# A change to a kernel

A Trainium2 kernel in raw Bass. Each change is traced through the code before it is run; then its result is given, and at the end why.

## The inputs

From the reference program:

~~~python
kernel_name = 'mk_decoder_postln_d4_seqx_r8_c1f794'
~~~

The reference program's inputs, by name, type and shape:

~~~text
x: float32 [32, 64, 256]
ctx_2048: float32 [32, 64, 256]
L0_attn_Wq: float32 [256, 256]
L0_attn_bq: float32 [256]
L0_attn_Wk: float32 [128, 256]
L0_attn_bk: float32 [128]
L0_attn_Wv: float32 [128, 256]
L0_attn_bv: float32 [128]
L0_attn_Wo: float32 [256, 256]
L0_attn_bo: float32 [256]
L0_attn_rand_matrix: float32 [8, 16]
L0_xattn_w: float32 [256]
L0_xattn_u: float32 [256]
L0_ffn_gate_w: float32 [16, 256]
L0_ffn_w_gate_up: float32 [16, 256, 352]
L0_ffn_w_down: float32 [16, 176, 256]
L0_ffn_shared_gate_up: float32 [256, 704]
L0_ffn_shared_down: float32 [352, 256]
L1_attn_W_qkvz: float32 [256, 12288]
L1_attn_W_ba: float32 [256, 64]
L1_attn_conv_w: float32 [8192, 4]
L1_attn_dt_bias: float32 [32]
L1_attn_A_log: float32 [32]
L1_attn_norm_weight: float32 [128]
L1_attn_W_out: float32 [4096, 256]
L1_xattn_Wq: float32 [256, 256]
L1_xattn_Wk: float32 [256, 256]
L1_xattn_Wv: float32 [256, 256]
L1_ffn_w1: float32 [1024, 256]
L1_ffn_b1: float32 [1024]
L1_ffn_w2: float32 [256, 1024]
L1_ffn_b2: float32 [256]
L2_attn_Wq: float32 [256, 1024]
L2_attn_Wk: float32 [256, 1024]
L2_attn_Wv: float32 [256, 2048]
L2_attn_Wg: float32 [256, 2048]
L2_attn_Ws: float32 [256, 1024]
L2_attn_Wo: float32 [2048, 256]
L2_attn_g_norm_weight: float32 [128]
L2_xattn_decay: float32 []
L2_xattn_W_in: float32 [256, 256]
L2_xattn_b_in: float32 [256]
L2_xattn_W_out: float32 [256, 256]
L2_xattn_b_out: float32 [256]
L2_xattn_gamma: float32 [256]
L2_xattn_beta: float32 [256]
L2_ffn_gate_w: float32 [64, 256]
L2_ffn_gu_w: float32 [64, 128, 256]
L2_ffn_dp_w: float32 [64, 256, 64]
L2_ffn_sh_gate_w: float32 [64, 256]
L2_ffn_sh_up_w: float32 [64, 256]
L2_ffn_sh_down_w: float32 [256, 64]
L2_ffn_sh_gate1_w: float32 [1, 256]
L3_attn_Wq: float32 [256, 256]
L3_attn_bq: float32 [256]
L3_attn_Wk: float32 [256, 256]
L3_attn_bk: float32 [256]
L3_attn_Wv: float32 [256, 256]
L3_attn_bv: float32 [256]
L3_attn_Wo: float32 [256, 256]
L3_attn_bo: float32 [256]
L3_ffn_W_router: float32 [256, 8]
L3_ffn_We_gate: float32 [8, 256, 176]
L3_ffn_We_up: float32 [8, 256, 176]
L3_ffn_We_down: float32 [8, 176, 256]
L3_ffn_Ws_gate: float32 [256, 352]
L3_ffn_Ws_up: float32 [256, 352]
L3_ffn_Ws_down: float32 [352, 256]
~~~

## The kernel

This version passes the check below. Parts that the changes do not touch are left out, as marked.

~~~python
from contextlib import ExitStack
import numpy as np
import concourse.bass as bass
from concourse import mybir
P = 128
SEQ = 64
BATCH = 32
D = 256
NTOK = BATCH * SEQ
TILES = NTOK // P
KC = D // P
BLK = 512
# ... lines 13 to 18 left out
AX = mybir.AxisListType
EXPERTS = {"f0": 16, "f2": 64, "f3": 8}
class Stage:
    def __init__(self, nc, name):
        self.nc, self.name, self.ctx, self.sems = nc, name, ExitStack(), []
# ... lines 24 to 30 left out
                def _(sp):
                    for s in self.sems:
                        sp.sem_clear(s)
        return self.ctx.__exit__(*a)
    def sb(self, name, shape):
        return self.ctx.enter_context(self.nc.sbuf_tensor(f"{self.name}_{name}", list(shape), F32))
    def ps(self, name, shape):
        return self.ctx.enter_context(self.nc.psum_tensor(f"{self.name}_{name}", list(shape), F32))
    def sem(self, name):
        self.sems.append(self.ctx.enter_context(self.nc.semaphore(f"{self.name}_{name}")))
        return self.sems[-1]
class Count:
    def __init__(self, eng, sem, per=0, turn=0):
        self.eng, self.sem, self.per, self.turn, self.n = eng, sem, per, turn, 0
    def __call__(self, ins):
        self.n += 1
        ins.then_inc(self.sem, 1)
        self.eng.wait_ge(self.sem, self.turn * self.per + self.n if self.per else self.n)
    def end(self):
        assert not self.per or self.n == self.per, f"{self.sem}: {self.n} steps in a pass, not {self.per}"
def prime(eng, *sems):
    for s in sems:
        eng.sem_inc(s, 1)
# ... lines 54 to 56 left out
def rows(ap, n):
    p, m = ap.shape
    return ap.rearrange("p (o m) -> p o m", o=1).to_broadcast([p, n, m])
def cols(ap, m):
    p, n = ap.shape
    return ap.rearrange("p (n o) -> p n o", o=1).to_broadcast([p, n, m])
def dyn(i, n):
    return bass.ds(i * n, n)
# ... lines 65 to 67 left out
        def _(sp):
            for dst, src in pairs:
                sp.dma_start(dst, src).then_inc(sem, 16)
            sp.wait_ge(sem, 16 * len(pairs))
class Norm:
    def __init__(self, st, u=""):
# ... lines 74 to 103 left out
        dve_step = st.sem("step")
        x_ready, stored, turned, xT_stored = st.sem("x_ready"), st.sem("stored"), st.sem("turned"), st.sem("xT")
# ... lines 106 to 118 left out
            def _(pool):
                prime(pool, stored, stored)
                with pool.Fori(0, NBLK // 2) as i:
                    for u in range(2):
                        g = i * 2 + u
                        pool.wait_ge(x_ready, g + 1)
                        pool.tensor_copy(G.x_tok[:, dyn(g, TPB), :], N[u].s[:, :, :]).then_inc(stored, 1)
# ... lines 126 to 151 left out
    xt = st.sb("xt", [P, KC, P])
# ... lines 153 to 156 left out
        def _(act):
            with act.Fori(0, TILES) as t:
                act.wait_ge(made, t + 1)
                act.copy(xt[:, :, :], G.xT[:, :, dyn(t, P)]).then_inc(copied, 1)
        @block.tensor
        def _(pe):
            prime(pe, made)
            with pe.Fori(0, TILES) as t:
                pe.wait_ge(copied, t + 1)
                pe.wait_ge(taken, t + 1)
                for k in range(KC):
                    last = pe.matmul(pl[:, :], xt[:, k, :], gate[:, k, :], start=(k == 0), stop=(k == KC - 1))
                last.then_inc(made, 1)
        @block.vector
        def _(dve):
            prime(dve, taken)
            with dve.Fori(0, TILES) as t:
                dve.wait_ge(made, t + 2)
                dve.tensor_copy(logits[:, dyn(t, 1), :], pl[:, :].rearrange("p (o e) -> p o e", o=1)).then_inc(taken, 1)
# ... lines 176 to 189 left out
def route_l0(nc, G, st, logits, combine, before16, before4):
    E, NG, GS, TOP, KEEP, SCALE = 16, 4, 4, 4, 2, 16.0
    cmp, tie, rank = st.sb("cmp", [P, TILES * E * E]), st.sb("tie", [P, TILES * E * E]), st.sb("rank", [P, TILES * E])
    best, keep = st.sb("best", [P, TILES, NG]), st.sb("keep", [P, TILES, NG])
    prob, mx, total = st.sb("prob", [P, TILES, E]), st.sb("mx", [P, TILES]), st.sb("total", [P, TILES])
    chosen = st.sb("chosen", [P, TILES, E])
    dve_step, shifted, exped = st.sem("rstep"), st.sem("shifted"), st.sem("exped")
# ... lines 197 to 216 left out
        def _(act):
            act.wait_ge(shifted, 1)
            act.activation(prob[:, :, :], prob[:, :, :], ACT.Exp).then_inc(exped, 1)
def route_l3(nc, G, st, logits, combine, before8):
    E, TOP = 8, 2
    cmp, tie, rank = st.sb("cmp", [P, TILES * E * E]), st.sb("tie", [P, TILES * E * E]), st.sb("rank", [P, TILES * E])
    prob, mx, total = st.sb("prob", [P, TILES, E]), st.sb("mx", [P, TILES]), st.sb("total", [P, TILES])
    chosen = st.sb("chosen", [P, TILES, E])
    dve_step, shifted, exped = st.sem("rstep"), st.sem("shifted"), st.sem("exped")
# ... lines 226 to 239 left out
        def _(act):
            act.wait_ge(shifted, 1)
            act.activation(prob[:, :, :], prob[:, :, :], ACT.Exp).then_inc(exped, 1)
def route_l2(nc, G, st, logits, combine):
    E, TOP = 64, 8
    GONE = -3.0e38
    best, left, mask = st.sb("best", [P, TILES, TOP]), st.sb("left", [P, TILES, E]), st.sb("mask", [P, TILES, E])
    prob, total = st.sb("prob", [P, TILES, E]), st.sb("total", [P, TILES])
    dve_step, shifted, exped = st.sem("rstep"), st.sem("shifted"), st.sem("exped")
# ... lines 249 to 265 left out
        def _(act):
            act.wait_ge(shifted, 1)
            act.activation(prob[:, :, :], prob[:, :, :], ACT.Exp).then_inc(exped, 1)
            act.activation(combine[:, :, E:E + 1], logits[:, :, E:E + 1], ACT.Sigmoid).then_inc(exped, 1)
def gated_experts(nc, G, tag, d):
    W, WO = d[f"{tag}_in_w"], d[f"{tag}_out_w"]
    FT = W.shape[0]
    E1 = EXPERTS[tag] + 1
    EW = d[f"{tag}_gate"].shape[2]
    with Stage(nc, tag) as st:
        combT = st.sb("combT", [E1, NTOK])
        sem = st.sem("loaded")
        with Stage(nc, tag + "r") as rt:
# ... lines 279 to 297 left out
            turned, stored = rt.sem("turned"), rt.sem("stored")
            with nc.Block() as block:
                @block.tensor
                def _(pe):
                    for t in range(TILES):
                        pe.transpose(pT[0:E1, t // TPB, (t % TPB) * P:(t % TPB + 1) * P], combine[:, t, :],
                                     G.ident[:, :]).then_inc(turned, 1)
                @block.vector
                def _(dve):
                    for b in range(NBLK):
                        dve.wait_ge(turned, TPB * (b + 1))
                        dve.tensor_copy(combT[:, b * BLK:(b + 1) * BLK], pT[0:E1, b, :]).then_inc(stored, 1)
# ... lines 310 to 316 left out
        py = st.ps("py", [P, TPB, D])
# ... lines 318 to 415 left out
def random_feature_attention(nc, G, tag, d):
# ... lines 417 to 420 left out
    HQ, HK, HD, NF = 16, 8, 16, 8
    H, QK = HQ + HK, (HQ + HK) * HD
    with Stage(nc, tag) as st:
# ... lines 424 to 426 left out
        rmat, ones = st.sb("rmat", [P, HK * NF]), st.sb("ones", [1, P])
        xt = st.sb("xt", [P, KC, P])
# ... lines 429 to 534 left out
            def _(sp):
                sp.sem_inc(z["o_sent"], 1)
                with sp.Fori(0, TILES) as t:
                    sp.wait_ge(z["o_ready"], t + 2)
                    for s in range(2):
                        sp.dma_start(heads_first[dyn(t * 2 + s, 1)].rearrange("o h t e -> (o t) h e"),
                                     o[s * SEQ:(s + 1) * SEQ, :].rearrange("p (h e) -> p h e", e=HD)).then_inc(z["o_sent"], 16)
                sp.wait_ge(z["o_sent"], TILES * 32 + 1)
# ... lines 543 to 545 left out
            def _(act):
                with act.Fori(0, TILES) as t:
                    act.wait_ge(z["o_turned"], t + 1)
                    act.copy(o[:, :].rearrange("p (o e) -> p o e", o=1), G.y[:, dyn(t, 1), :]).then_inc(z["o_here"], 1)
                    act.wait_ge(z["o_turned"], t + 2)
                    act.copy(oT[:, :, :], pOT[:, :, :]).then_inc(z["ot_kept"], 1)
            @block.vector
            def _(dve):
                prime(dve, z["done"])
                with dve.Fori(0, TILES) as t:
                    dve.wait_ge(z["y_made"], t + 1)
                    dve.tensor_scalar(G.y[:, dyn(t, 1), :], pY[:, :].rearrange("p (o e) -> p o e", o=1), 1.0, None,
                                      ALU.mult).then_inc(z["done"], 1)
# ... lines 559 to 571 left out
def wkv(nc, G, tag, d):
    S1 = SEQ + 1
    NEG = -1e38
    with Stage(nc, tag) as st:
# ... lines 576 to 581 left out
        py = st.ps("py", [P, TILES, D])
        v_here, dve_step, half1, exp1 = st.sem("v_here"), st.sem("step"), st.sem("half1"), st.sem("exp1")
        half2, exp2, made, turned, v_used = st.sem("half2"), st.sem("exp2"), st.sem("made"), st.sem("turned"), st.sem("v_used")
# ... lines 585 to 591 left out
            def _(sp):
                for c in range(KC):
                    if c:
                        sp.wait_ge(v_used, c)
                    sp.dma_start(vT[:, :], d["ctxT"][:, c, :]).then_inc(v_here, 16)
# ... lines 597 to 644 left out
            def _(pe):
                for c in range(KC):
                    pe.wait_ge(made, c + 1)
                    for t in range(TILES):
                        ins = pe.transpose(py[:, t, c * P:(c + 1) * P], yT[:, c, t * P:(t + 1) * P], G.ident[:, :])
                        if t % TPB == TPB - 1:
                            ins.then_inc(turned, 1)
def ternary_ffn(nc, G, tag, d):
    FF = 1024
    FT = FF // P
    with Stage(nc, tag) as st:
        w1, w2 = st.sb("w1", [P, KC * FF]), st.sb("w2", [P, FT * D])
        q1, q2 = st.sb("q1", [P, KC, FF]), st.sb("q2", [P, FT, D])
        b1, b2, ones = st.sb("b1", [P, FT]), st.sb("b2", [1, D]), st.sb("ones", [1, P])
# ... lines 659 to 663 left out
        py, psum = st.ps("py", [P, TPB, D]), st.ps("psum", [P, 2])
# ... lines 665 to 684 left out
            def _(pe):
                pe.wait_ge(parted, 1)
                pe.matmul(psum[:, :], allp[:, :], part[:, :], start=True, stop=True).then_inc(summed, 1)
# ... lines 688 to 691 left out
        H = FT // 2
# ... lines 693 to 731 left out
def ema_summary(nc, G, tag, d):
    with Stage(nc, tag) as st:
        ctx = st.sb("ctx", [P, KC, NTOK])
        w_in, w_out = st.sb("w_in", [P, KC, D]), st.sb("w_out", [P, KC, D])
        b_in, b_out = st.sb("b_in", [P, KC]), st.sb("b_out", [1, D])
        gamma, beta, ones = st.sb("gamma", [P, D]), st.sb("beta", [P, D]), st.sb("ones", [P, SEQ])
# ... lines 738 to 747 left out
        load(nc, loads, st.sem("loaded"))
        dstep, kept, averaged, barred, b_ready = st.sem("dstep"), st.sem("kept"), st.sem("averaged"), st.sem("barred"), st.sem("b_ready")
        summed, s_ready, spread = st.sem("summed"), st.sem("s_ready"), st.sem("spread")
# ... lines 751 to 756 left out
                def _(act):
                    act.activation(keep[:, :], decay[:, :], ACT.Sigmoid).then_inc(kept, 1)
# ... lines 759 to 813 left out
            def _(act):
                with act.Fori(0, NBLK) as g:
                    norm_root(act, N, g)
# ... lines 817 to 823 left out
def mixer_layouts(a, i):
# ... lines 825 to 828 left out
    HD = 16
    half = lambda m: m.reshape(-1, 2, HD // 2, *m.shape[1:])[:, ::-1].reshape(m.shape)
# ... lines 831 to 835 left out
    pos = (np.arange(P) % SEQ).astype(np.float32)
# ... lines 837 to 849 left out
def rms_heads_attention(nc, G, tag, d):
    H, HD, EPS = 32, 8, 1e-6
    HC = H // KC
    with Stage(nc, tag) as st:
        qn, kn, ctxT = st.sb("qn", [P, KC, NTOK]), st.sb("kn", [P, KC, NTOK]), st.sb("ctxT", [P, KC, NTOK])
        wq, wk, wv = (st.sb(m, [P, KC, D]) for m in ("wq", "wk", "wv"))
        head_sum, of_head = st.sb("head_sum", [P, P]), st.sb("of_head", [P, HC])
# ... lines 857 to 905 left out
        prob = [st.sb(f"prob{c}", [P, HC, SEQ]) for c in range(KC)]
        vx, rec = st.sb("vx", [P, H, HD + 1]), st.sb("rec", [P, H])
        pS = [st.ps(f"pS{c}", [P, HC, SEQ]) for c in range(KC)]
        pV, pO = st.ps("pV", [P, D]), st.ps("pO", [P, H, HD + 1])
        copied, spread, v_made, scored, v_kept, exped, attended, done, ones_set, dstep = (st.sem(m) for m in (
            "copied", "spread", "v_made", "scored", "v_kept", "exped", "attended", "done", "ones_set", "dstep"))
        def tiles(eng, front, body):
            front(0)
            with eng.Fori(0, TILES - 1) as t:
                body(t, t + 1)
            body(TILES - 1, None)
        with nc.Block() as block:
# ... lines 918 to 923 left out
                def body(t, m):
                    act.wait_ge(attended, t + 1)
                    for c in range(KC):
                        act.wait_ge(scored, t * KC + c + 1)
                        act.activation(prob[c][:, :, :], pS[c][:, :, :], ACT.Exp, scale=HD ** -0.5).then_inc(exped, 1)
                    if m is not None:
                        take_tile(m)
# ... lines 931 to 937 left out
            def _(pool):
                with pool.Fori(0, TILES) as t:
                    spread_heads(pool, 1, t)
            @block.vector
            def _(dve):
# ... lines 943 to 945 left out
                def front(m):
                    spread_heads(dve, 0, m)
                    keep_v(m)
# ... lines 949 to 963 left out
            def _(pe):
                def values(m):
                    pe.wait_ge(copied, m + 1)
                    for k in range(KC):
                        last = pe.matmul(pV[:, :], ct[:, k, :], wv[:, k, :], start=(k == 0), stop=(k == KC - 1))
                    last.then_inc(v_made, 1)
                def scores(m):
# ... lines 971 to 977 left out
                def front(m):
                    values(m)
                    scores(m)
# ... lines 981 to 997 left out
def causal_attention(nc, G, tag, d):
    H, HD = 16, 16
    HC = H // KC
    SCALE = HD ** -0.5
    NAMES = ["wq", "wqr", "wk", "wkr"]
    with Stage(nc, tag) as st:
# ... lines 1004 to 1006 left out
        bv, bo, ones = st.sb("bv", [1, D]), st.sb("bo", [1, D]), st.sb("ones", [1, P])
        cos_t, sin_t = st.sb("cos", [P, SEQ]), st.sb("sin", [P, SEQ])
        of_head, hide = st.sb("of_head", [P, HC]), st.sb("hide", [P, SEQ])
# ... lines 1010 to 1043 left out
        qt, kt, xt, xs = (st.sb(m, [P, KC, P]) for m in ("qt", "kt", "xt", "xs"))
        kx = [[st.sb(f"kx{c}{s}", [P, HC, SEQ]) for s in range(2)] for c in range(KC)]
        S, E, ET = st.sb("S", [P, H, SEQ]), st.sb("E", [P, H, SEQ]), st.sb("ET", [P, H // 2, P])
        v, o, oT = st.sb("v", [P, 2, D]), st.sb("o", [P, D]), st.sb("oT", [P, KC, P])
        mx, den = st.sb("mx", [P, H]), st.sb("den", [P, H])
        pS, pV, pT = st.ps("pS", [P, H, SEQ]), st.ps("pV", [P, 2, D]), st.ps("pT", [P, H // 2, P])
        pO, last_bank = st.ps("pO", [P, 2 * BLK]), st.ps("pOT_Y", [P, 2, D])
# ... lines 1051 to 1055 left out
        def tiles(eng, front, body):
            front(0)
            with eng.Fori(0, TILES - 1) as t:
                body(t, t + 1)
            body(TILES - 1, None)
        with nc.Block() as block:
            @block.scalar
            def _(act):
                def take_tile(m):
# ... lines 1065 to 1068 left out
                    act.copy(xs[:, :, SEQ:P], G.xT[:, :, dyn(m * 2, SEQ)]).then_inc(z["copied"], 1)
                def keep_v(m):
                    act.wait_ge(z["v_made"], m + 1)
                    act.copy(v[:, :, :], pV[:, :, :]).then_inc(z["v_kept"], 1)
                def exp(m):
                    act.wait_ge(z["shifted"], m + 1)
                    act.activation(E[:, :, :], S[:, :, :], ACT.Exp).then_inc(z["exped"], 1)
                def front(m):
                    take_tile(m)
                    keep_v(m)
                    exp(m)
                def body(t, m):
                    act.wait_ge(z["turned"], t + 1)
                    act.copy(ET[:, :, :], pT[:, :, :]).then_inc(z["et_kept"], 1)
                    if m is not None:
                        take_tile(m)
                        act.wait_ge(z["attended"], t + 1)
                        keep_v(m)
                    act.wait_ge(z["o_turned"], t + 1)
                    act.copy(oT[:, :, :], pOT).then_inc(z["ot_kept"], 1)
                    act.wait_ge(z["y_made"], t + 1)
                    act.copy(G.y[:, dyn(t, 1), :], pY.rearrange("p (o e) -> p o e", o=1)).then_inc(z["done"], 1)
# ... lines 1091 to 1095 left out
            def _(pool):
                with pool.Fori(0, TILES) as t:
                    pool.wait_ge(z["copied"], t + 1)
                    pool.wait_ge(z["scored"], t + 1)
                    for c in range(KC):
                        for s in range(2):
                            pool.tensor_tensor(kx[c][s][:, :, :], rows(kt[:, c, s * SEQ:(s + 1) * SEQ], HC),
                                               cols(of_head[:, :], SEQ), ALU.mult).then_inc(z["spread"], 1)
            @block.vector
            def _(dve):
                def shift(m):
                    step = Count(dve, z["dstep"], 4, m)
                    dve.wait_ge(z["scored"], m + 2)
                    step(dve.scalar_tensor_tensor(S[:, :, :], pS[:, :, :], SCALE, rows(hide[:, :], H), ALU.mult, ALU.add))
                    step(dve.tensor_reduce(mx[:, :], S[:, :, :], AX.X, ALU.max))
                    dve.tensor_tensor(S[:, :, :], S[:, :, :], cols(mx[:, :], SEQ), ALU.subtract).then_inc(z["shifted"], 1)
                def body(t, m):
                    step = Count(dve, z["dstep"], 4, t)
                    step.n = 2
                    dve.wait_ge(z["exped"], t + 1)
# ... lines 1116 to 1118 left out
                    dve.wait_ge(z["attended"], t + 1)
                    for odd in range(2):
                        part = pO[:, odd * BLK:odd * BLK + H // 2 * HD].rearrange("p (h e) -> p h e", e=HD)
                        scale = cols(den[:, :].rearrange("p (h two) -> p h two", two=2)[:, :, odd], HD)
# ... lines 1123 to 1125 left out
                    if m is not None:
                        shift(m)
                tiles(dve, shift, body)
            @block.tensor
            def _(pe):
                def values(m):
                    pe.wait_ge(z["copied"], m + 1)
                    for j, src in enumerate((xt, xs)):
                        for k in range(KC):
                            pe.matmul(pV[:, j, :], src[:, k, :], w["wv"][:, k, :], start=(k == 0), stop=False)
                        last = pe.matmul(pV[:, j, :], ones[:, :], bv[:, :], start=False, stop=True)
                    last.then_inc(z["v_made"], 1)
                def scores(m):
                    pe.wait_ge(z["spread"], (m + 1) * 2 * KC)
                    for c in range(KC):
                        for s in range(2):
                            last = pe.matmul(pS[s * SEQ:(s + 1) * SEQ, c * HC:(c + 1) * HC, :],
                                             qt[:, c, s * SEQ:(s + 1) * SEQ], kx[c][s][:, :, :], start=True, stop=True)
                    last.then_inc(z["scored"], 1)
                def front(m):
                    values(m)
                    scores(m)
                def body(t, m):
                    pe.wait_ge(z["exped"], t + 1)
                    for hh in range(H // 2):
                        last = pe.transpose(pT[:, hh, :], E[:, 2 * hh:2 * hh + 2, :], G.ident[:, :])
                    last.then_inc(z["turned"], 1)
                    pe.wait_ge(z["v_kept"], t + 1)
                    pe.wait_ge(z["done"], t + 1)
                    if m is not None:
                        values(m)
                    hold(pe, G, z["et_kept"], t + 1, pO[:, 0:1])
                    for h in range(H):
                        for s in range(2):
                            r = slice((h % 2) * SEQ, (h % 2 + 1) * SEQ)
                            last = pe.matmul(pO_of(h)[s * SEQ:(s + 1) * SEQ, :], ET[r, h // 2, s * SEQ:(s + 1) * SEQ],
                                             v[r, int(h % 2 != s), h * HD:(h + 1) * HD], start=True, stop=True)
                    last.then_inc(z["attended"], 1)
                    if m is not None:
                        scores(m)
                    pe.wait_ge(z["o_ready"], t + 1)
                    for c in range(KC):
                        last = pe.transpose(pOT[:, c, :], o[:, c * P:(c + 1) * P], G.ident[:, :])
                    last.then_inc(z["o_turned"], 1)
                    pe.wait_ge(z["ot_kept"], t + 1)
                    for c in range(KC):
                        pe.matmul(pY, oT[:, c, :], w["wo"][:, c, :], start=(c == 0), stop=False)
                    pe.matmul(pY, ones[:, :], bo[:, :], start=False, stop=True).then_inc(z["y_made"], 1)
# ... lines 1174 to 1363 stand in the diff
    a["of_head8"] = block_ones(1, P, 16, rw=8)
    a["of_head16"] = block_ones(1, P, 8, rw=16)
    both = np.concatenate([i["L1_xattn_Wk"], i["L1_xattn_Wv"]], axis=0)
    a["x1_wq"], a["x1_wk"], a["x1_wv"] = (feature_major(w) for w in (i["L1_xattn_Wq"], both[0::2], both[1::2]))
    pair = np.arange(256).reshape(-1, 2)[:, ::-1].reshape(-1)
    wq, bq, wk, bk = (i[f"L3_attn_{m}"] for m in ("Wq", "bq", "Wk", "bk"))
    for n, w in (("wq", wq), ("wqr", wq[pair]), ("wk", wk), ("wkr", wk[pair]), ("wv", i["L3_attn_Wv"]), ("wo", i["L3_attn_Wo"])):
        a[f"a3_{n}"] = feature_major(w)
    a["a3_bias"] = np.ascontiguousarray(np.stack([column(b) for b in (bq, bq[pair], bk, bk[pair])], axis=1))
    a["a3_bv"], a["a3_bo"] = i["L3_attn_bv"].reshape(1, D), i["L3_attn_bo"].reshape(1, D)
    inv = np.float32(10000.0) ** (-np.arange(0, 16, 2, dtype=np.float32) / 16)
    ang = np.arange(SEQ, dtype=np.float32)[None, :] * inv.astype(np.float32)[(np.arange(P) % 16) // 2][:, None]
    sign = np.where(np.arange(P) % 2 == 0, -1.0, 1.0).astype(np.float32)[:, None]
# ... lines 1377 to 1386 stand in the diff
    PROBS = TPB * 2
    PASSES = HP * NBLK
    FRONT_STEPS, BACK_STEPS = 6, 2
    EPS = 1e-5
    CLAMP = 32.0
    with Stage(nc, tag) as st:
        w = st.sb("w", [P, KC, 3 * P + 4 * P])
        wo = st.sb("wo", [P, 2, D])
        tri, qmask, gain = st.sb("tri", [P, P]), st.sb("qmask", [P, P]), st.sb("gain", [P, DV])
        load(nc, [(tri[:, :], d["causal_T"]), (qmask[:, :], d["causal_T_scaled"]),
                  (gain[:, :], d["a2_gain"].to_broadcast([P, DV]))], st.sem("loaded"))
        xt = st.sb("xt", [P, KC, BLK])
        qT, kT, esT = st.sb("qT", [P, BLK]), st.sb("kT", [P, BLK]), st.sb("esT", [P, BLK])
        es = st.sb("es", [P, TPB, P])
        v, gate = st.sb("v", [P, TPB, 2 * DV]), st.sb("gate", [P, TPB, 2 * DV])
        A, B = st.sb("A", [P, PROBS, P]), st.sb("B", [P, PROBS, P])
        rz, ok = st.sb("rz", [P, PROBS, M]), st.sb("ok", [P, PROBS, M])
        pzT, top, stat = st.sb("pzT", [P, TPB, P]), st.sb("top", [P, PROBS]), st.sb("stat", [P, PROBS])
        o, sq, oT = st.sb("o", [P, PROBS, DV]), st.sb("sq", [P, PROBS, DV]), st.sb("oT", [P, PROBS, P])
        b0, b1, b2, b3 = (st.ps(f"b{j}", [P, BLK]) for j in range(4))
        w0, w1 = st.ps("w0", [P, 2 * BLK]), st.ps("w1", [P, 2 * BLK])
        names = ("w_here", "wo_here", "copied", "projected", "qk_kept", "clipped", "es_ready", "es_turned", "es_kept", "a_made",
                 "a_ready", "ok_made", "shifted", "exped", "pz_ready", "pz_turned", "pz_kept", "v_made", "v_kept", "g_made",
                 "gate_kept", "b_made", "b_ready", "o_made", "o_taken", "gated", "squared", "var_ready", "rooted", "o_ready",
                 "o_turned", "ot_kept", "y_made", "done", "y_zero", "front_step", "back_step")
        z = {m: st.sem(m) for m in names}
        w8 = lambda ap, n: ap.rearrange("p (j n) -> p j n", n=n)
        def passes(eng, front_only, body):
            front_only()
            with eng.Fori(0, PASSES - 1) as n:
                body(n, n + 1)
            body(PASSES - 1, None)
        with nc.Block() as block:
            @block.sync
            def _(sp):
                with sp.Fori(0, HP) as hp:
                    sp.wait_ge(z["g_made"], hp * NBLK + 1)
                    sp.dma_start(w[:, :, :], d["a2_w"][dyn(hp, 1)].rearrange("o p k n -> (o p) k n")).then_inc(z["w_here"], 16)
                    sp.wait_ge(z["y_made"], hp * NBLK + 1)
                    sp.dma_start(wo[:, :, :], d["a2_wo"][dyn(hp, 1)].rearrange("o p k n -> (o p) k n")).then_inc(z["wo_here"], 16)
            @block.scalar
            def _(act):
                prime(act, z["ot_kept"])
                def copy_x(m):
                    act.wait_ge(z["g_made"], m + 1)
                    act.copy(xt[:, :, :], G.xT[:, :, dyn(m % NBLK, BLK)]).then_inc(z["copied"], 1)
                def keep_projected(m):
                    act.wait_ge(z["projected"], m + 1)
                    act.copy(qT[:, :], b0[:, :])
                    act.copy(kT[:, :], b1[:, :]).then_inc(z["qk_kept"], 1)
                    act.wait_ge(z["clipped"], m + 1)
                    act.activation(esT[:, :], esT[:, :], ACT.Exp).then_inc(z["es_ready"], 1)
                    act.wait_ge(z["es_turned"], m + 1)
                    act.copy(es[:, :, :], w8(b3[:, :], P)).then_inc(z["es_kept"], 1)
                def exp_ok(m):
                    act.wait_ge(z["shifted"], m + 1)
                    act.activation(ok[:, :, :], ok[:, :, :], ACT.Exp).then_inc(z["exped"], 1)
                def keep_v(m):
                    act.wait_ge(z["v_made"], m + 1)
                    act.copy(v[:, :, :], w8(w0[:, :], 2 * DV)).then_inc(z["v_kept"], 1)
# ... lines 1447 to 1455 left out
                def body(n, m):
# ... lines 1457 to 1460 left out
                    act.copy(pzT[:, :, :], w8(b3[:, :], P)).then_inc(z["pz_kept"], 1)
# ... lines 1462 to 1472 left out
                    act.copy(oT[:, :, :], w8(w0[:, :], P)).then_inc(z["ot_kept"], 1)
# ... lines 1474 to 1477 left out
            def _(dve):
# ... lines 1479 to 1483 left out
                def mask_A(m):
                    dve.wait_ge(z["a_made"], m + 1)
                    dve.tensor_tensor(A[:, :, :], w8(w0[:, :], P), rows(qmask[:, :], PROBS), ALU.mult).then_inc(z["a_ready"], 1)
# ... lines 1487 to 1489 left out
                def shift_ok(m, step):
                    step(dve.tensor_tensor(ok[:, :, :], w8(b0[:, :], M), rz[:, :, :], ALU.mult))
                    step(dve.tensor_reduce(top[:, :], ok[:, :, :], AX.X, ALU.max))
                    dve.tensor_tensor(ok[:, :, :], ok[:, :, :], cols(top[:, :], M), ALU.subtract).then_inc(z["shifted"], 1)
# ... lines 1494 to 1538 left out
                    dve.tensor_tensor(y, y, w8(w1[:, :], D), ALU.add).then_inc(z["done"], 1)
# ... lines 1540 to 1636 left out
    cut = lambda m: np.transpose(W[m].reshape(KC, P, HP, -1), (2, 1, 0, 3))
# ... lines 1638 to 1644 left out
def delta_gates(nc, G, tag, d, g_all, b_all):
    NV = 32
    with Stage(nc, tag + "g") as st:
# ... lines 1648 to 1653 left out
        dstep, sized, exped, summed, logged, beta = (st.sem(m) for m in ("dstep", "sized", "exped", "summed", "logged", "beta"))
# ... lines 1655 to 1677 left out
            def _(act):
                act.wait_ge(sized, 1)
                act.activation(e[:, :, :], e[:, :, :], ACT.Exp, scale=-1.0)
                act.activation(a_log[:, :], a_log[:, :], ACT.Exp).then_inc(exped, 1)
                act.wait_ge(summed, 1)
                act.activation(ln[:, :, :], u[:, :, :], ACT.Ln).then_inc(logged, 1)
                act.activation(ba[:, :, 0:NV], ba[:, :, 0:NV], ACT.Sigmoid).then_inc(beta, 1)
def gated_delta(nc, G, tag, d):
# ... lines 1686 to 1690 left out
    EPS = 1e-6
    GROUPS, GP = 2, PROBS // 2
    FRONT_STEPS, BACK_STEPS = 10, 5
    with Stage(nc, tag) as st:
# ... lines 1695 to 1698 left out
        eye, upto, after = st.sb("eye", [P, SEQ]), st.sb("upto", [P, SEQ]), st.sb("after", [P, SEQ])
# ... lines 1700 to 1703 left out
        xt = st.sb("xt", [P, KC, BLK])
# ... lines 1705 to 1729 left out
        half = [slice(0, SEQ), slice(SEQ, P)]
# ... lines 1731 to 1736 left out
        with nc.Block() as block:
# ... lines 1738 to 1749 left out
            def _(pool):
                with pool.Fori(0, PASSES) as n:
                    pool.wait_ge(z["n_ready"], n + 1)
                    for l in range(1, LEVELS):
                        pool.tensor_tensor(C[:, l, :, :], N[:, :, :], rows(level[:, l, :], PROBS),
                                           ALU.mult).then_inc(z["c_ready"], 1)
            @block.scalar
            def _(act):
# ... lines 1758 to 1778 left out
                def keep_v(m):
                    act.wait_ge(z["rooted_qk"], m + 1)
                    act.wait_ge(z["v_turned"], m + 1)
                    for t in range(TPB):
                        last = act.activation(V[:, 2 * t:2 * t + 2, :], v3(w0[:, t * D:(t + 1) * D], DV), ACT.Copy,
                                              scale=rt[:, 0, TPB + t:TPB + t + 1])
# ... lines 1785 to 1827 left out
            def _(dve):
# ... lines 1829 to 1838 left out
                def convolve(m, step, pair, tap):
# ... lines 1840 to 1843 left out
                    for j in (2 * pair, 2 * pair + 1):
                        out = v3(conv[:, j, :], SEQ)
                        src, scale = pre[:, j, :, tap:tap + SEQ], cw[:, j, tap:tap + 1]
# ... lines 1847 to 1930 left out
                    dve.tensor_tensor(y, y, v3(w1[:, :], D), ALU.add).then_inc(z["done"], 1)
# ... lines 1932 to 2079 left out
    G = Globals()
    with Stage(nc, "g") as st:
        G.x_tok, G.y = st.sb("x_tok", [P, TILES, D]), st.sb("y", [P, TILES, D])
        G.xT = st.sb("xT", [P, KC, NTOK])
        G.ident, G.zero = st.sb("ident", [P, P]), st.sb("zero", [P, BLK])
# ... lines 2085 to 2095 left out
            def _(sp):
                sp.dma_start(out, G.x_tok[:, :, :]).then_inc(stored, 16)
                sp.wait_ge(stored, 16)
# ... lines 2099 to 2104 left out
def pack_experts(gate, up, down, owner):
    F = gate.shape[1]
    FT = -(-F // P)
    parts = []
# ... lines 2109 to 2115 left out
    return np.ascontiguousarray(np.concatenate(parts, axis=2)), np.ascontiguousarray(down)
# ... lines 2117 to 2165 left out
~~~

## The check

Each version is built for the chip and then run in the instruction-level simulator with its race detector on. The run must end, and the outputs must be finite and agree with the reference within bounds. A version can fail by a data race, a semaphore race, a deadlock, NaN or inf, wrong values, a read of memory that it has not written, or a refusal by the build. The simulator fills memory that was never written with NaN and refuses most reads of bytes that still belong to an earlier tile.

## Change 1, to the kernel above

~~~diff
--- before.py
+++ after.py
@@ -1174,190 +1174,162 @@
                 prime(pe, z["scored"])
                 tiles(pe, front, body)
 def feature_attention(nc, G, tag, d):
-    HD, H = 8, 8
+    HD, GR, QUADS, UNITS = 8, 4, 4, 8
+    WIDE = 32 + HD
     SCALE = HD ** -0.5
-    AUG = SEQ + H
-    WIDE = P + HD
     with Stage(nc, tag) as st:
         ctxT, ctx = st.sb("ctxT", [P, KC, NTOK]), st.sb("ctx", [P, TILES, D])
-        of_head, minus_head = st.sb("of_head", [P, H]), st.sb("minus_head", [AUG, H])
+        of_head, ones = st.sb("of_head", [P, GR]), st.sb("ones", [P, P])
+        sum_of = st.sb("sum_of", [P, GR, 32])
         load(nc, [(ctxT[:, :, :], d["ctxT"]), (ctx[:, :, :], d["ctx_tok"]), (of_head[:, :], d["x3_of_head"]),
-                  (minus_head[:, :], d["x3_minus_head"])], st.sem("loaded"))
-        xt, kmask = st.sb("xt", [P, D]), st.sb("kmask", [P, H, D])
-        kaug = [st.sb(f"kaug{s}", [AUG, D]) for s in range(2)]
-        qaug = [st.sb(f"qaug{s}", [AUG, H, D]) for s in range(2)]
-        vx = [[st.sb(f"vx{s}{c}", [P, H * WIDE]) for c in range(KC)] for s in range(2)]
-        mx = st.sb("mx", [P, 2 * KC, P])
-        prob = [[st.sb(f"prob{s}{c}", [P, H, D]) for c in range(KC)] for s in range(2)]
-        rec = [st.sb(f"rec{s}", [SEQ, D]) for s in range(2)]
-        pX, pS = st.ps("pX", [P, 4, D]), [st.ps(f"pS{u}", [P, 4, D]) for u in range(2)]
-        pM, pO = st.ps("pM", [P, 2 * KC, P]), st.ps("pO", [P, 2, D])
-        names = ["set_up", "x_here", "k_ready", "v_ready", "q_ready", "scored", "maxed", "m_turned", "aug_ready", "exped",
-                 "shifted", "attended", "done", "dstep", "k_masked"]
+                  (ones[:, :], d["all_ones"]), (sum_of[:, :, :], d["x3_sum_of"])], st.sem("loaded"))
+        minus = st.sb("minus", [P, P])
+        kmask = [st.sb(f"kmask{u}", [P, GR, D]) for u in range(2)]
+        xmask = [st.sb(f"xmask{u}", [P, GR, D]) for u in range(2)]
+        vz = [st.sb(f"vz{u}", [P, KC, GR * GR * WIDE]) for u in range(2)]
+        mx, neg = st.sb("mx", [P, KC, GR, GR]), st.sb("neg", [P, GR * D])
+        prob = [st.sb(f"prob{k}", [P, GR, 2, D]) for k in range(QUADS)]
+        rec = st.sb("rec", [P, D])
+        pX, pS = st.ps("pX", [P, 2, BLK]), st.ps("pS", [P, GR, BLK])
+        pO, pD = st.ps("pO", [P, BLK]), st.ps("pD", [P, BLK])
+        pM = pX[:, :, :].rearrange("p a b -> p (a b)")
+        names = ("set_up", "k_here", "x_masked", "v_ready", "scored", "maxed", "m_turned", "m_kept", "shifted", "exped",
+                 "attended", "inverted", "done")
         z = {m: st.sem(m) for m in names}
+        quad = [slice(32 * g, 32 * g + 32) for g in range(GR)]
+        units = [(c, half, pair) for c in range(KC) for half in range(2) for pair in range(2)]
+        parts = [(c, half) for c in range(KC) for half in range(2)]
         with nc.Block() as block:
             @block.vector
             def _(dve):
-                for s in range(2):
-                    dve.memset(kaug[s][SEQ:AUG, :], 1.0)
-                    for c in range(KC):
-                        dve.memset(vx[s][c][:, :], 0.0)
-                dve.memset(mx[:, :, :], 0.0).then_inc(z["set_up"], 1)
-                dve.wait_ge(z["set_up"], 1)
-                for s in range(2):
-                    for c in range(KC):
-                        v = vx[s][c][:, :].rearrange("p (h q) -> p h q", q=WIDE)
-                        dve.memset(v[:, :, SEQ:SEQ + HD], 1.0)
-        parts = [(j // 4, (j // 2) % 2, j % 2) for j in range(8)]
-        def tiles(eng, front, body):
-            front(0)
-            with eng.Fori(0, TILES - 1) as t:
-                body(t, t + 1)
-            body(TILES - 1, None)
+                for u in range(2):
+                    last = dve.memset(vz[u][:, :, :], 0.0)
+                last.then_inc(z["set_up"], 1)
+            @block.scalar
+            def _(act):
+                act.mul(minus[:, :], G.ident[:, :], -1.0).then_inc(z["set_up"], 1)
         with nc.Block() as block:
+            @block.sync
+            def _(sp):
+                for t in range(TILES):
+                    if t >= 2:
+                        sp.wait_ge(z["scored"], (t - 1) * UNITS)
+                    sp.dma_start(kmask[t % 2][:, :, :], d["x3_kmask"][t]).then_inc(z["k_here"], 16)
             @block.gpsimd
             def _(pool):
-                def values(m):
-                    for s in range(2):
-                        for c in range(KC):
-                            v = vx[s][c][:, :].rearrange("p (h q) -> p h q", q=WIDE)[:, :, 0:HD]
-                            src = ctxT[:, c, dyn(m * 2 + s, SEQ)].rearrange("p (h e) -> p h e", e=HD)
-                            pool.tensor_copy(v, src).then_inc(z["v_ready"], 1)
-                    pool.wait_ge(z["v_ready"], m * 4 + 4)
-                def queries(m):
-                    pool.wait_ge(z["x_here"], m + 1)
-                    for s in range(2):
-                        r = slice(s * SEQ, (s + 1) * SEQ)
-                        pool.tensor_tensor(qaug[s][0:SEQ, :, :], rows(xt[r, :], H), cols(of_head[r, :], D),
-                                           ALU.mult).then_inc(z["q_ready"], 1)
-                        pool.wait_ge(z["q_ready"], m * 2 + s + 1)
-                def front(m):
-                    values(m)
-                    queries(m)
-                def body(t, m):
-                    if m is None:
-                        return
-                    pool.wait_ge(z["shifted"], t * 8 + 8)
-                    queries(m)
-                    pool.wait_ge(z["attended"], t + 1)
-                    values(m)
-                tiles(pool, front, body)
+                for t in range(TILES):
+                    if t >= 2:
+                        pool.wait_ge(z["shifted"], (t - 1) * QUADS)
+                    pool.tensor_tensor(xmask[t % 2][:, :, :], rows(G.x_tok[:, t, :], GR), cols(of_head[:, :], D),
+                                       ALU.mult).then_inc(z["x_masked"], 1)
+                    if t >= 2:
+                        pool.wait_ge(z["attended"], (t - 1) * QUADS)
+                    for c in range(KC):
+                        dst = vz[t % 2][:, c, :].rearrange("p (g j q) -> p g j q", g=GR, q=WIDE)[:, :, :, 0:HD]
+                        src = ctxT[:, c, t * P:(t + 1) * P].rearrange("p (g j e) -> p g j e", g=GR, j=GR)
+                        pool.tensor_copy(dst, src).then_inc(z["v_ready"], 1)
             @block.scalar
             def _(act):
-                def take_x(m):
-                    act.copy(xt[:, :].rearrange("p (o m) -> p o m", o=1), G.x_tok[:, dyn(m, 1), :]).then_inc(z["x_here"], 1)
-                def take_keys(m):
-                    for s in range(2):
-                        act.copy(kaug[s][0:SEQ, :].rearrange("p (o m) -> p o m", o=1),
-                                 ctx[s * SEQ:(s + 1) * SEQ, dyn(m, 1), :]).then_inc(z["k_ready"], 1)
-                def front(m):
-                    take_x(m)
-                    take_keys(m)
-                def body(t, m):
-                    if m is not None:
-                        act.wait_ge(z["q_ready"], t * 2 + 2)
-                        act.wait_ge(z["scored"], t * 8 + 8)
-                        take_x(m)
-                    for j, (s, c, half) in enumerate(parts):
-                        act.wait_ge(z["shifted"], t * 8 + j + 1)
-                        act.activation(prob[s][c][:, half * 4:half * 4 + 4, :], pS[j % 2][:, :, :], ACT.Exp,
-                                       scale=SCALE).then_inc(z["exped"], 1)
-                    if m is not None:
-                        take_keys(m)
-                tiles(act, front, body)
+                def keep_maxima(t):
+                    act.wait_ge(z["m_turned"], t + 1)
+                    act.copy(neg[:, :], pM).then_inc(z["m_kept"], 1)
+                keep_maxima(0)
+                for t in range(TILES):
+                    for k in range(QUADS):
+                        act.wait_ge(z["shifted"], t * QUADS + k + 1)
+                        if t:
+                            act.wait_ge(z["attended"], (t - 1) * QUADS + k + 1)
+                        for pair in range(2):
+                            act.activation(prob[k][:, 2 * pair:2 * pair + 2, :, :],
+                                           pS[:, 2 * pair:2 * pair + 2, :].rearrange("p g (j m) -> p g j m", j=2), ACT.Exp,
+                                           scale=SCALE).then_inc(z["exped"], 1)
+                    if t < TILES - 1:
+                        keep_maxima(t + 1)
             @block.vector
             def _(dve):
-                prime(dve, z["done"])
-                def key_masks(m):
-                    dve.tensor_tensor(kmask[:, :, :], ctx[:, dyn(m, 1), :].to_broadcast([P, H, D]),
-                                      cols(of_head[:, :], D), ALU.mult).then_inc(z["k_masked"], 1)
-                def maxima(m):
-                    for j, (s, c, half) in enumerate(parts):
-                        dve.wait_ge(z["scored"], m * 8 + j + 1)
-                        dve.tensor_reduce(mx[:, j // 2, SEQ + half * 4:SEQ + half * 4 + 4], pX[:, :, :], AX.X,
-                                          ALU.max).then_inc(z["maxed"], 1)
-                    dve.wait_ge(z["m_turned"], m + 1)
-                    for s in range(2):
-                        turned = pM[SEQ:AUG, s * KC:(s + 1) * KC, :].rearrange("p c m -> p (c m)")
-                        dve.tensor_tensor(qaug[s][SEQ:AUG, :, :], rows(turned, H), cols(minus_head[SEQ:AUG, :], D),
-                                          ALU.mult).then_inc(z["aug_ready"], 1)
-                def body(t, m, following):
-                    if m is not None:
-                        maxima(m)
-                    if following is not None:
-                        key_masks(following)
-                    step = Count(dve, z["dstep"], 2, t)
-                    dve.wait_ge(z["attended"], t + 1)
-                    for s in range(2):
-                        step(dve.reciprocal(rec[s][:, :], pO[SEQ:P, s, :]))
-                    for s in range(2):
-                        last = dve.tensor_tensor(G.y[s * SEQ:(s + 1) * SEQ, dyn(t, 1), :],
-                                                 pO[0:SEQ, s:s + 1, :], rec[s][:, :].rearrange("p (o m) -> p o m", o=1),
-                                                 ALU.mult)
-                    last.then_inc(z["done"], 1)
-                    step.end()
-                key_masks(0)
+                def maxima(t):
+                    for i, (c, half, pair) in enumerate(units):
+                        dve.wait_ge(z["scored"], t * UNITS + i + 1)
+                        dve.tensor_reduce(mx[:, c, 2 * pair:2 * pair + 2, 2 * half:2 * half + 2],
+                                          pX[:, :, :].rearrange("p g (j n) -> p g j n", j=2), AX.X, ALU.max
+                                          ).then_inc(z["maxed"], 1)
                 maxima(0)
-                key_masks(1)
-                with dve.Fori(0, TILES - 2) as t:
-                    body(t, t + 1, t + 2)
-                body(TILES - 2, TILES - 1, None)
-                body(TILES - 1, None, None)
+                for t in range(TILES):
+                    if t < TILES - 1:
+                        maxima(t + 1)
+                    dve.wait_ge(z["attended"], (t + 1) * QUADS)
+                    dve.reciprocal(rec[:, :], pD[:, 0:D]).then_inc(z["inverted"], 1)
+                    dve.wait_ge(z["inverted"], t + 1)
+                    dve.tensor_tensor(G.y[:, t, :], pO[:, 0:D], rec[:, :], ALU.mult).then_inc(z["done"], 1)
             @block.tensor
             def _(pe):
-                def scores(m, j):
-                    s, c, half = parts[j]
-                    if j == 0:
-                        pe.wait_ge(z["x_here"], m + 1)
-                        pe.wait_ge(z["k_masked"], m + 1)
-                    else:
-                        pe.wait_ge(z["maxed"], m * 8 + j)
-                    r = slice(s * SEQ, (s + 1) * SEQ)
-                    for hh in range(2):
-                        h = half * 4 + hh * 2
-                        last = pe.matmul(pX[:, hh * 2:hh * 2 + 2, :], xt[r, c * P:(c + 1) * P],
-                                         kmask[r, h:h + 2, :], start=True, stop=True)
+                def scores(t, i):
+                    c, half, pair = units[i]
+                    if i == 0:
+                        pe.wait_ge(z["k_here"], 16 * (t + 1))
+                        if t:
+                            pe.wait_ge(z["m_kept"], t)
+                    if t or i:
+                        pe.wait_ge(z["maxed"], t * UNITS + i)
+                    for b in range(2):
+                        r = quad[2 * pair + b]
+                        last = pe.matmul(pX[:, b, :], G.x_tok[r, t, c * P:(c + 1) * P],
+                                         kmask[t % 2][r, 2 * half:2 * half + 2, :], start=True, stop=True)
                     last.then_inc(z["scored"], 1)
-                def turn_maxima(m):
-                    pe.wait_ge(z["maxed"], m * 8 + 8)
-                    for g in range(2 * KC):
-                        last = pe.transpose(pM[:, g, :], mx[:, g, :], G.ident[:, :])
+                def turn_maxima(t):
+                    pe.wait_ge(z["maxed"], (t + 1) * UNITS)
+                    for j in range(GR):
+                        for c in range(KC):
+                            for g in range(GR):
+                                last = pe.matmul(pM[quad[g], j * D + c * P:j * D + (c + 1) * P],
+                                                 mx[:, c, g, j:j + 1].to_broadcast([P, 32]), minus[:, :], start=True, stop=True)
                     last.then_inc(z["m_turned"], 1)
-                def shifted_scores(t, j):
-                    s, c, half = parts[j]
-                    if j == 0:
-                        pe.wait_ge(z["aug_ready"], t * 2 + 2)
-                        pe.wait_ge(z["q_ready"], t * 2 + 2)
-                        pe.wait_ge(z["k_ready"], t * 2 + 2)
-                    if j >= 2:
-                        pe.wait_ge(z["exped"], t * 8 + j - 1)
-                    for hh in range(2):
-                        h = half * 4 + hh * 2
-                        last = pe.matmul(pS[j % 2][:, hh * 2:hh * 2 + 2, :], kaug[s][:, c * P:(c + 1) * P],
-                                         qaug[s][:, h:h + 2, :], start=True, stop=True)
+                def shifted_scores(t, k):
+                    c, half = parts[k]
+                    if k == 0:
+                        pe.wait_ge(z["m_kept"], t + 1)
+                        pe.wait_ge(z["x_masked"], t + 1)
+                    if t or k:
+                        pe.wait_ge(z["exped"], 2 * (t * QUADS + k))
+                    for g in range(GR):
+                        pe.matmul(pS[:, g, :], ctx[quad[g], t, c * P:(c + 1) * P], xmask[t % 2][quad[g], 2 * half:2 * half + 2, :],
+                                  start=True, stop=False)
+                    for g in range(GR):
+                        last = pe.matmul(pS[:, g, :], ones[32 * g:32 * g + 1, :], neg[32 * g:32 * g + 1, half * BLK:(half + 1) * BLK],
+                                         start=False, stop=True)
                     last.then_inc(z["shifted"], 1)
-                def front(m):
-                    for j in range(8):
-                        scores(m, j)
-                    turn_maxima(m)
-                def body(t, m):
-                    for j in range(8):
-                        shifted_scores(t, j)
-                        if m is not None and j >= 1:
-                            scores(m, j - 1)
-                    if m is not None:
-                        scores(m, 7)
-                        turn_maxima(m)
-                    pe.wait_ge(z["exped"], t * 8 + 8)
-                    pe.wait_ge(z["v_ready"], t * 4 + 4)
-                    pe.wait_ge(z["done"], t + 1)
-                    for s in range(2):
-                        for c in range(KC):
-                            for h in range(H):
-                                last = pe.matmul(pO[:, s, :], vx[s][c][:, h * P:(h + 1) * P], prob[s][c][:, h, :],
-                                                 start=(c == 0 and h == 0), stop=(c == KC - 1 and h == H - 1))
+                def attend(t, k):
+                    c, half = parts[k]
+                    pe.wait_ge(z["exped"], 2 * (t * QUADS + k + 1))
+                    if k == 0:
+                        pe.wait_ge(z["v_ready"], (t + 1) * KC)
+                        if t:
+                            pe.wait_ge(z["done"], t)
+                    for out in (pO, pD):
+                        for b in range(2):
+                            j = 2 * half + b
+                            for g in range(GR):
+                                lhsT = sum_of[:, j, :] if out is pD else vz[t % 2][:, c, g * GR * WIDE + j * 32:g * GR * WIDE + j * 32 + 32]
+                                last = pe.matmul(out[quad[g], 0:D], lhsT, prob[k][:, g, b, :],
+                                                 start=(k == 0 and b == 0), stop=(k == QUADS - 1 and b == 1))
                     last.then_inc(z["attended"], 1)
-                tiles(pe, front, body)
+                pe.wait_ge(z["set_up"], 3)
+                for i in range(UNITS):
+                    scores(0, i)
+                turn_maxima(0)
+                for t in range(TILES):
+                    more = t < TILES - 1
+                    for k in range(QUADS):
+                        shifted_scores(t, k)
+                        if more:
+                            scores(t + 1, 2 * k)
+                        if k:
+                            attend(t, k - 1)
+                        if more:
+                            scores(t + 1, 2 * k + 1)
+                    if more:
+                        turn_maxima(t + 1)
+                    attend(t, QUADS - 1)
 MIXERS.update({"x1": rms_heads_attention, "a3": causal_attention, "x3": feature_attention})
 def more_layouts(a, i):
     a["head_sum8"] = block_ones(8)
@@ -1377,10 +1349,13 @@
     a["a3_cos"], a["a3_sin"] = np.cos(ang).astype(np.float32), (np.sin(ang) * sign).astype(np.float32)
     pos = np.arange(P) % SEQ
     a["hide_later"] = np.where(np.arange(SEQ)[None, :] > pos[:, None], -1e30, 0.0).astype(np.float32)
-    a["x3_of_head"] = (pos[:, None] // 8 == np.arange(8)[None, :]).astype(np.float32)
-    m = np.zeros((SEQ + 8, 8), np.float32)
-    m[SEQ:] = -np.eye(8, dtype=np.float32)
-    a["x3_minus_head"] = m
+    head = np.arange(P) % 32 // 8
+    a["x3_of_head"] = (head[:, None] == np.arange(4)[None, :]).astype(np.float32)
+    a["x3_sum_of"] = np.ascontiguousarray(np.broadcast_to(
+        (np.arange(32)[None, :] // 8 == np.arange(4)[:, None]).astype(np.float32), (P, 4, 32)))
+    spread = np.zeros((TILES, P, 4, D), np.float32)
+    spread[:, np.arange(P), head, :] = i["ctx_2048"].reshape(TILES, P, D)
+    a["x3_kmask"] = spread
 def slot_attention(nc, G, tag, d):
     H, DK, DV, M = 16, 64, 128, 64
     HP = H // 2
~~~

### Trace

1. Inventory, in diff order.
- Constants: GR=4, QUADS=4, UNITS=8, WIDE=40. `of_head` is [P,4]; `ones`, `sum_of` and `minus` are new.
- Buffers: `kmask`, `xmask` and `vz` ×2, `mx` [P,2,4,4], `neg` [P,1024], `prob` ×4, `rec`. PSUM: `pX` 2 banks, `pS` 4, `pO` 1, `pD` 1, with `pM` a view of `pX`.
- Semaphores: 13 names; `k_here`, `x_masked`, `m_kept` and `inverted` are new, `set_up` stays.
- Setup block: DVE zeroes `vz`, ACT writes `minus`, both raising `set_up`.
- Main block: SP loads `kmask`, Pool makes `xmask` and `vz`, ACT keeps maxima and exponentials, DVE does maxima and the final division, PE runs `scores`, `turn_maxima`, `shifted_scores` and `attend`.
- Layouts: `x3_of_head`, `x3_sum_of` and `x3_kmask` replace the old tables.

2. Space. PSUM is 2+4+1+1 = 8 banks, the same total as before (2+4+1+1). SBUF in this stage: ctxT 16 KiB, ctx 16, kmask 8, xmask 8, vz 10, prob 32, neg 4, small ones about 3, near 97 KiB. The globals printed add about 50.5 KiB. That leaves ample room.

3. Does `vz` select the right head? The write view puts head j of quadrant g at g\*160 + j\*40, 8 columns wide. The stationary slice starts at g\*160 + j\*32 and is 32 wide, so the values sit at relative columns 8j..8j+7. For j=0 the next block starts at 40, past 32; for j=3 the preceding block ends at relative -9. Only zeros surround the values, and they come from the setup memset. `sum_of[:, j, :]` has ones in the same columns, so `pD` matches `pO` row for row.

4. Maxima. Unit (c, half, pair) reads `pX` as [P,2,2,256] and writes `mx[:, c, 2pair.., 2half..]`, shape [P,2,2]. `turn_maxima` multiplies a broadcast column of `mx` by -I, giving -max along the free axis on 32 partitions of quadrant g, at j\*256 + c\*128. `neg[32g, half*512:...]` then holds j = 2half and 2half+1, the order of the moving operand in `shifted_scores`. Shapes and signs agree.

5. PSUM rules. In `shifted_scores` bank g gets only row tile g: `ctx[quad[g]]`, then `ones[32g]`. In `scores` bank b gets one row tile per unit, and the next unit waits on `maxed`. In `attend` four groups share a bank but lie in different quadrants. The Trainium skill's PSUM page makes the cleared region one bank by the written quadrants, so the starts at k=0, b=0 do not disturb each other.

6. Setup order, with counts. Which instructions raise `set_up`?
- DVE: `for u in range(2): last = dve.memset(vz[u]...)`, then `last.then_inc(z["set_up"], 1)` outside the loop. That is one increment for two memsets.
- ACT: `act.mul(minus...).then_inc(z["set_up"], 1)`. That is one more.
- The main block has no increment of `set_up` on SP, Pool, ACT, DVE or PE, and no `prime` call names it.
The total is 1 + 1 = 2.

7. Who waits on it? PE opens with `pe.wait_ge(z["set_up"], 3)`. Could a third increment be hidden? The function body is printed whole in the hunk, and `z` is local to it. `load` uses a separate semaphore, `loaded`. The stage's `sem_clear` can only lower a value. Each `then_inc` carries 1 and runs once, with no loop around it. The value stays 2 and PE never passes this wait.

8. Consequences by hand. PE issues no `scores(0, 0)`, so `scored` stays 0. DVE waits at `scored` >= 1 in `maxima(0)`. ACT waits at `m_turned` >= 1 in `keep_maxima(0)`. SP issues loads for t=0 and t=1, then waits at `scored` >= 8. Pool finishes t=0 and t=1, then waits at `shifted` >= 4. All five engines are stopped, and none can raise `set_up`.

9. Another suspicion: `k_here`. SP issues the loads for t=0 and t=1 with no wait between them, both adding 16 to one semaphore, while PE would wait for 16 at t=0. The Trainium skill's DMA page says two DMAs in flight on one semaphore can fill each other's count, so that wait could pass before tile 0 has landed. This is a real hazard, but the wait stands behind the `set_up` wait in PE's program and is never reached.

10. Remaining reuse, had PE run. `neg` is rewritten after ACT has seen `shifted` reach (t+1)\*4, so its readers are done. `pX` is reused for scores of t+1 only after `m_kept` >= t+1. `prob[k]` waits on the matching `attended` of the tile before. `kmask[t%2]` is reloaded after `scored` reaches (t-1)\*8, which covers every unit of tile t-2. `vz` waits on `attended` (t-1)\*4, covering tile t-2. `pO` and `pD` wait on `done` >= t. These orders hold.

11. Weighing. The stuck wait is certain on every schedule: a threshold of 3 against two increments, at the head of PE's stream. The shared DMA semaphore would be a semaphore race, but it lies behind that wait. The run should stop with every engine waiting, so a deadlock is forecast.

Verdict before the run: it deadlocks (chance of passing: 2 in 100).

### Result

The version deadlocked.

~~~text
DeadlockException: Deadlock detected!
simulate(): machine quiescent with 40 timeline(s) still parked — deadlock:
  core 0 I-9031: parked on SemWait { wait: SyncWait { sync_type: semaphore, id: 124, ant_name: Some("x3_scored"), wait_mode: sem_ge_imm, wait_value: Some(8), wait_reg: None }, receive_overhead_ns: 0 }
  core 0 I-9067: parked on SemWait { wait: SyncWait { sync_type: semaphore, id: 128, ant_name: Some("x3_shifted"), wait_mode: sem_ge_imm, wait_value: Some(4), wait_reg: None }, receive_overhead_ns: 35 }
  core 0 I-9139: parked on SemWait { wait: SyncWait { sync_type: semaphore, id: 126, ant_name: Some("x3_m_turned"), wait_mode: sem_ge_imm, wait_value: Some(1), wait_reg: None }, receive_overhead_ns: 8 }
[cut]
~~~

## Trying a fix

Steps 6 to 8 found it: the printed lines are SP parked on `x3_scored` 8, Pool on `x3_shifted` 4 and ACT on `x3_m_turned` 1; PE's line is cut. The threshold must be 2. Step 9's `k_here` race, hidden behind it, is mended at SP.

~~~diff
--- before.py
+++ after.py
@@ -1215,4 +1215,6 @@
                     if t >= 2:
                         sp.wait_ge(z["scored"], (t - 1) * UNITS)
+                    if t:
+                        sp.wait_ge(z["k_here"], 16 * t)
                     sp.dma_start(kmask[t % 2][:, :, :], d["x3_kmask"][t]).then_inc(z["k_here"], 16)
             @block.gpsimd
@@ -1314,5 +1316,5 @@
                                                  start=(k == 0 and b == 0), stop=(k == QUADS - 1 and b == 1))
                     last.then_inc(z["attended"], 1)
-                pe.wait_ge(z["set_up"], 3)
+                pe.wait_ge(z["set_up"], 2)
                 for i in range(UNITS):
                     scores(0, i)
~~~

Two increments now meet a threshold of 2, so PE starts. SP issues load t only after `k_here` has reached 16 * t, which places each load's increments after those that PE's wait counts. The new wait needs only loads already issued, so it adds no cycle. The counts in step 10 hold; the remaining risk is a fault in the main block, which has never run. Chance of passing: 88 in 100.

The patched version passed the check.

The run confirms that PE now starts and that the main block ends with right values; it was not on a chip. The patch cures both faults, though the `k_here` hunk was not tested alone. It gives up having two `kmask` loads in flight, which one semaphore per slot would keep. The forecast's "the main block, which has never run" is false: by step 8, SP and Pool had issued work there.

## Why change 1 failed

A `wait_ge` above the total of all increments never passes: plain arithmetic. Before the change DVE's one increment met DVE's wait for 1. A chip would hang too: the Trainium skill's hang-debugging page lists unsatisfiable semaphore waits. Not run there.

For `k_here`, an uncounted increment must be ordered after the wait or after the counted increments. The old kernel built `kmask` on DVE, with no DMA per tile.

The trace in hindsight. The forecast of a deadlock was right. Steps 6 and 7 decided it, and step 8 gave the same thresholds that the message prints.

The second fault, in step 9, was the single `k_here` shared by two loads in flight. SP issued both loads in the failing run, but PE never reached its wait on `k_here`, so that result does not test it. The patched version does not have it, as SP waits for the earlier loads before it issues the next. Its pass shows that the simulator accepts the mask selection, maxima, PSUM use and reuse orders of steps 3, 4, 5 and 10; on a chip they are not run.

To carry over. When a rewrite changes the increments or the waits of a semaphore, as in this setup block, count the increments that it really gets, noting a `then_inc` placed after a loop rather than inside it. No wait for at least a count may ask for more than that total.
